# A change to a kernel

A Trainium2 kernel in raw Bass. Each change is traced through the code before it is run; then its result is given, and at the end why.

## The inputs

From the reference program:

~~~python
kernel_name = 'mk_adaln_d2_jaxref_r4_17a8da'
~~~

The reference program's inputs, by name, type and shape:

~~~text
L0_attn_x: float32 [4, 1024, 256]
L0_attn_Wq: float32 [256, 256]
L0_attn_bq: float32 [256]
L0_attn_Wk: float32 [256, 256]
L0_attn_bk: float32 [256]
L0_attn_Wv: float32 [256, 256]
L0_attn_bv: float32 [256]
L0_attn_Wo: float32 [256, 256]
L0_attn_bo: float32 [256]
L0_ffn_gamma_light: float32 [256]
L0_ffn_wq_light: float32 [256, 512]
L0_ffn_wkv_light: float32 [256, 1024]
L0_ffn_wo_light: float32 [512, 256]
L0_ffn_q_routing_token: float32 [256]
L0_ffn_kv_routing_token: float32 [256]
L0_ffn_gamma_heavy: float32 [256]
L0_ffn_wq_heavy: float32 [256, 512]
L0_ffn_wkv_heavy: float32 [1024, 256]
L0_ffn_wo_heavy: float32 [512, 256]
L0_c: float32 [4, 256]
L0_wmod: float32 [256, 1536]
L1_attn_time_decay: float32 [256]
L1_attn_time_mix_k: float32 [256]
L1_attn_time_mix_v: float32 [256]
L1_attn_time_mix_r: float32 [256]
L1_attn_Wk: float32 [256, 256]
L1_attn_Wv: float32 [256, 256]
L1_attn_Wr: float32 [256, 256]
L1_attn_Wo: float32 [256, 256]
L1_ffn_wqkv: float32 [2, 256, 1536]
L1_ffn_q_scale: float32 [2, 64]
L1_ffn_k_scale: float32 [2, 64]
L1_ffn_wo: float32 [2, 512, 256]
L1_ffn_ln_g: float32 [2, 256]
L1_ffn_ln_b: float32 [2, 256]
L1_ffn_w1: float32 [2, 256, 1364]
L1_ffn_b1: float32 [2, 1364]
L1_ffn_w2: float32 [2, 682, 256]
L1_ffn_b2: float32 [2, 256]
L1_c: float32 [4, 256]
L1_wmod: float32 [256, 1536]
~~~

## The kernel

This version passes the check below. Parts that the changes do not touch are left out, as marked.

~~~python
from contextlib import ExitStack
import numpy as np
import concourse.bass as bass
from concourse import mybir
F32 = mybir.dt.float32
BF16 = mybir.dt.bfloat16
I32 = mybir.dt.int32
ACT = mybir.ActivationFunctionType
ALU = mybir.AluOpType
AX_X = mybir.AxisListType.X
P = 128
B, T, D = 4, 1024, 256
DK = D // P
TP = T + 1
NB = 512
NBLK = T // NB
WIN = 128
NW = T // WIN
A_H, A_HD = 16, 16
A_G = 4
HEADS, DH = 8, 64
HID = HEADS * DH
HM = HID // P
NQ, NKV, FETCH = 256, 512, 9.0 / 8.0
# ... lines 25 to 28 left out
LN_EXP = "natural_log_exp_and_others"
LN_EPS = 1e-5
NORM2_MIN = 1e-24
LN2 = float(np.log(2.0))
LN_SHIFT = 20
ONE = 1
def upto(i, per, k):
    return i * per + k
class Chain:
    def __init__(self, eng, sem, i, per):
        self.eng, self.sem, self.i, self.per, self.n = eng, sem, i, per, 0
# ... lines 40 to 47 left out
        self.nc, self.ctx, self.tag, self.sems = nc, ctx, tag, []
    def sb(self, name, shape, dt=F32):
        return self.ctx.enter_context(self.nc.sbuf_tensor(f"{self.tag}_{name}", shape, dt))
    def ps(self, name, shape=(P, 512), dt=F32):
        return self.ctx.enter_context(self.nc.psum_tensor(f"{self.tag}_{name}", list(shape), dt))
    def sem(self, name):
        if not self.sems:
            self.ctx.callback(self.clear)
        self.sems.append(self.nc.alloc_semaphore(f"{self.tag}_{name}"))
        self.nc.sync.sem_inc(self.sems[-1], ONE)
        return self.sems[-1]
# ... lines 59 to 61 left out
def col(b, off, n):
    return bass.ds(b * TP + 1 + off, n)
# ... lines 64 to 72 left out
        s_load, s_exp, s_c, s_mm, s_v, s_zero = (s.sem(x) for x in ("load", "exp", "c", "mm", "v", "zero"))
        MOD = g["MOD"]
# ... lines 75 to 130 left out
        xc, sq, h, hs = (s.sb(n, [P, DK, NB]) for n in ("xc", "sq", "h", "hs"))
        lv, rs, l2, r2 = (s.sb(n, [P, NB]) for n in ("lv", "rs", "l2", "r2"))
        p_mean, p_var, p_nn = s.ps("p_mean"), s.ps("p_var"), s.ps("p_nn")
        s_mean, s_xc, s_sq, s_var, s_rs, s_v, s_a, s_h = (
            s.sem(x) for x in ("mean", "xc", "sq", "var", "rs", "v", "a", "h"))
        s_h2, s_nn, s_n2, s_r2, s_rt, s_st, s_out, s_load, s_y = (
            s.sem(x) for x in ("h2", "nn", "n2", "r2_", "rt", "st", "out", "load", "y"))
        MOD, X, Y = g["MOD"], g["X"], g["Y"]
# ... lines 139 to 234 left out
def split_stage(nc, g, d):
    with ExitStack() as ctx:
        s = Scope(nc, ctx, "sp")
        wqk = s.sb("wqk", [P, DK, 4, P])
        wv = s.sb("wv", [P, DK, D])
        bqk, bv = s.sb("bqk", [P, 4]), s.sb("bv", [P, D])
        xc, sq, hn = (s.sb(n, [P, DK, NB]) for n in ("xc", "sq", "hn"))
        lv, rs = s.sb("lv", [P, NB]), s.sb("rs", [P, NB])
# ... lines 243 to 247 left out
        p_v = [s.ps(f"p_v{k}") for k in range(2)]
# ... lines 249 to 251 left out
        X, MOD = g["X"], g["MOD"]
# ... lines 253 to 257 left out
        with nc.Block() as block:
# ... lines 259 to 332 left out
            def _(dve):
                dve.wait_ge(s_load, ONE + 64)
                dve.wait_ge(s_ini, ONE + 2)
                for b, c, i in blocks(dve):
# ... lines 337 to 342 left out
                    dve.wait_ge(s_rs, ONE + i + 1)
                    for k in range(DK):
                        link(dve.tensor_tensor(xc[:, k, :], xc[:, k, :], rs[:, :], ALU.mult))
                    dve.wait_ge(s_pv, ONE + 2 * i)
# ... lines 347 to 352 left out
                    for x in range(4):
                        dve.wait_ge(s_px, ONE + upto(i, 4, x + 1))
                        dve.tensor_scalar(f[:, x, :], p_x[x][:, :], bqk[:, x:x + 1], float(A_HD) ** -0.5 if x < 2 else 1.0,
                                          ALU.add, ALU.mult).then_inc(s_fe, 1)
                    dve.wait_ge(s_out, ONE + 16 * 28 * i)
                    for n in range(2):
                        dve.wait_ge(s_pv, ONE + upto(i, 2, n + 1))
                        for q in range(2):
                            ins = dve.tensor_tensor(v[:, 2 * n + q, :, 0:A_HD],
                                                    p_v[n][:, q * D:(q + 1) * D].rearrange("p (h e) -> p h e", e=A_HD),
                                                    bv[:, :].rearrange("p (h e) -> p h e", e=A_HD), ALU.add)
                        ins.then_inc(s_ve, 1)
                    dve.wait_ge(s_c1, ONE + i + 1)
                    dve.wait_ge(s_fe, ONE + 4 * i + 4)
                    dve.wait_ge(s_r2, ONE + i)
# ... lines 368 to 374 stand in the diff
    steps = [(n, kt) for n in range(2) for kt in range(4 * n + 4)]
    units = [(t, c, j) for t in range(NT) for c in range(t // 4 + 1) for j in range(4)]
    NS, NU = 4 * len(steps), len(units)
    PER_STEP = -(-NU // (len(steps) - 2))
    with ExitStack() as ctx:
        s = Scope(nc, ctx, "ca")
# ... lines 381 to 383 left out
        mp, nm, m_r = s.sb("mp", [P, NT, 2, 4]), s.sb("nm", [P, NT, 4]), s.sb("m_r", [P, NT, 4])
        n3 = s.sb("n3", [P, NT, 4, 32], BF16)
        mt = s.sb("mt", [P, T], BF16)
        pt = s.sb("pt", [P, 2, 4, 512])
        osb, rden = s.sb("osb", [P, 2, 512]), s.sb("rden", [P, 2, 512])
        mqk, mkq, idb = (s.sb(n, [P, P], BF16) for n in ("mqk", "mkq", "idb"))
        den = s.sb("den", [P, P])
        p_1 = [s.ps(f"p_1{n}") for n in range(2)]
        p_s = [s.ps(f"p_s{n}") for n in range(4)]
        p_o, p_m = s.ps("p_o"), s.ps("p_m")
        names = "load ini lda ldb ldc s1 mxa mxb dv mt me md st ex pv oe dn rd on".split()
        (s_load, s_ini, s_lda, s_ldb, s_ldc, s_s1, s_mxa, s_mxb, s_dv, s_mt, s_me, s_md, s_st, s_ex, s_pv, s_oe, s_dn, s_rd,
         s_on) = (s.sem(x) for x in names)
        s_ld = (s_lda, s_ldb, s_ldc)
        s_mx = (s_mxa, s_mxb)
# ... lines 399 to 405 left out
        with nc.Block() as block:
            @block.sync
            def _(sp):
                for dst, name in ((mqk, "mqk"), (mkq, "mkq"), (idb, "idb"), (den, "den")):
                    sp.dma_start(dst[:, :], d[name]).then_inc(s_load, 16)
                def load(r, u):
# ... lines 412 to 418 left out
                def maxima(r, u):
                    sp.wait_ge(s_me, ONE + r + 1)
                    for j in range(4):
                        sp.dma_start(qs[u][R0:R0 + 3, j, :], mt[32 * j:32 * j + 3, :]).then_inc(s_md, 16)
# ... lines 423 to 425 left out
                def body(r, u):
                    sp.wait_ge(s_pv, ONE + NS * r)
                    load(r + 2, (u + 2) % RING)
                    maxima(r + 1, (u + 1) % RING)
# ... lines 430 to 440 left out
            def _(pool):
# ... lines 442 to 446 left out
                def body(r, i, u, more):
                    for n in range(2):
                        pool.wait_ge(s_rd, ONE + upto(r, 2, n + 1))
                        pool.wait_ge(s_oe, ONE + upto(r, 2, n + 1))
                        pool.tensor_tensor(OA[:, bass.ds(r, 1), n * 512:(n + 1) * 512], osb[:, n:n + 1, :], rden[:, n:n + 1, :],
                                           ALU.mult).then_inc(s_on, 1)
                rounds(pool, body)
            @block.tensor
            def _(pe):
# ... lines 456 to 475 left out
                def scores(r, u, st):
                    n, kt = steps[st]
                    c0 = max(0, kt * P - n * 512)
                    diag = kt * P >= n * 512
                    for j in range(4):
                        pe.wait_ge(s_ex, ONE + upto(r, NS, max(0, 4 * st - 3 + j)))
                        ins = pe.matmul(p_s[j][:, c0:512], ks[u][0:R0 + 3, j, kt * P:(kt + 1) * P],
                                        qs[u][0:R0 + 3, j, n * 512 + c0:(n + 1) * 512], start=True, stop=not diag)
                        if diag:
                            ins = pe.matmul(p_s[j][:, c0:c0 + P], idb[:, :], mkq[:, :], start=False, stop=True)
                        ins.then_inc(s_st, 1)
                def values(r, u, st):
                    n, kt = steps[st]
                    c0 = max(0, kt * P - n * 512)
                    for j in range(4):
                        if j == 0 and kt == 0:
                            pe.wait_ge(s_oe, ONE + upto(r, 2, n))
                        pe.wait_ge(s_ex, ONE + upto(r, NS, 4 * st + j + 1))
                        pe.matmul(p_o[32 * j:32 * j + 32, c0:512], vg[u][:, kt, j, :], pt[:, st % 2, j, c0:512],
                                  start=(kt == 0), stop=(kt == 4 * n + 3), tile_position=(0, 32 * j)).then_inc(s_pv, 1)
                def denominators(r, n):
                    pe.wait_ge(s_oe, ONE + upto(r, 2, n + 1))
# ... lines 498 to 501 left out
                def body(r, i, u, more):
                    pe.wait_ge(s_md, ONE + 64 * (r + 1))
                    done = 0
                    for st in range(len(steps)):
                        scores(r, u, st)
                        if more:
                            upper = min(NU, PER_STEP * (st + 1))
                            for n in range(done, upper):
                                first_pass(r + 1, i + (u + 1) // RING, (u + 1) % RING, n)
                            done = upper
                        if st:
                            values(r, u, st - 1)
                        if st == 6:
                            pe.wait_ge(s_me, ONE + r + 1)
                            pe.wait_ge(s_rd, ONE + 2 * r)
                            denominators(r, 0)
                    values(r, u, len(steps) - 1)
                    pe.wait_ge(s_rd, ONE + 2 * r + 1)
                    if more:
                        turn_maxima(r + 1)
                        pe.wait_ge(s_me, ONE + r + 2)
                    denominators(r, 1)
# ... lines 524 to 530 stand in the diff
                        for j in range(4):
                            act.wait_ge(s_st, ONE + upto(r, NS, 4 * st + j + 1))
                            act.wait_ge(s_pv, ONE + upto(r, NS, max(0, 4 * st - 7 + j)))
                            act.activation(pt[:, st % 2, j, c0:512], p_s[j][:, c0:512], ACT.Exp).then_inc(s_ex, 1)
                rounds(act, body)
            @block.vector
            def _(dve):
                dve.wait_ge(s_ini, ONE + 2 + RING)
                def maximum(r, n):
# ... lines 540 to 542 left out
                    dve.tensor_reduce(mp[:, t, c, j:j + 1], p_1[n % 2][:, 0:c1 - c0], AX_X, ALU.max).then_inc(s_mx[n % 2], 1)
# ... lines 544 to 570 left out
                def body(r, i, u, more):
                    done = 0
                    for st in range(len(steps)):
                        if more:
                            upper = min(NU, PER_STEP * (st + 1))
                            for n in range(done, upper):
                                maximum(r + 1, n)
                            done = upper
                        if st == 4:
                            copy_sums(r, 0)
                        if st == 6:
                            reciprocals(r, 0)
                        if st == len(steps) - 2 and more:
                            split_maxima(r + 1)
                    copy_sums(r, 1)
                    if more:
                        copy_turned(r + 1)
                    reciprocals(r, 1)
                rounds(dve, body)
    with ExitStack() as ctx:
        s = Scope(nc, ctx, "co")
        wo = s.sb("wo", [P, A_G, D])
        bo = s.sb("bo", [P, DK])
        t_ = s.sb("t", [P, DK, NB])
        p_w = [s.ps(f"p_w{k}") for k in range(DK)]
        s_load, s_mm, s_t, s_x = (s.sem(x) for x in ("load", "mm", "t_", "x"))
        X, MOD = g["X"], g["MOD"]
# ... lines 598 to 632 left out
def routing_stage(nc, g, d):
    with ExitStack() as ctx:
        s = Scope(nc, ctx, "ro")
        CH = T // 16
        S, t, e, sc, gt, eq, cs, sel, f, one = (s.sb(n, [P, CH]) for n in "S t e sc gt eq cs sel f one".split())
# ... lines 638 to 640 left out
        mx, u, nm, sm, L, Tt, C, cnt, tk, need = (s.sb(n, [P, 1]) for n in "mx u nm sm L Tt C cnt tk need".split())
        row, row8, rowr = s.sb("row", [1, P]), s.sb("row8", [1, 8]), s.sb("rowr", [1, P])
        slots, fs = s.sb("slots", [8, T]), s.sb("fs", [8, T])
        p_row, p_one, p_t = s.ps("p_row"), s.ps("p_one"), s.ps("p_t")
# ... lines 645 to 648 left out
        with nc.Block() as block:
# ... lines 650 to 704 left out
            def _(dve):
# ... lines 706 to 726 left out
                with dve.Fori(0, NBITS) as i:
# ... lines 728 to 730 left out
                    dve.tensor_scalar(gt[:, :], sc[:, :], C[:, :], 0.0, ALU.is_ge, ALU.add,
                                      accum_out=cnt[:, :]).then_inc(s_bv, 1)
# ... lines 733 to 754 left out
                dve.tensor_tensor(f[:, :], f[:, :], sc[:, :], ALU.add).then_inc(s_fin, 1)
                dve.wait_ge(s_tr, ONE + 1)
                dve.tensor_copy(g["SLOT"][:, :], p_t[:, 0:64]).then_inc(s_low, 1)
                dve.tensor_copy(g["FAC"][:, :], p_t[:, 64:128]).then_inc(s_low, 1)
def window_stage(nc, g, d, tag, local, layer=0):
    with ExitStack() as ctx:
        s = Scope(nc, ctx, tag)
# ... lines 762 to 782 stand in the diff
            mask = s.sb("mask", [P, 5, KW], BF16)
            idb = s.sb("idb", [P, P], BF16)
# ... lines 785 to 802 stand in the diff
                src = d["local"][layer] if local else d["light"]
                for dst, name in ((wq, "wq"), (wk, "wk"), (wv, "wv"), (wo, "wo")):
                    sp.dma_start(dst[:, :, :], src[name].rearrange("(k p) n -> p k n", p=P)).then_inc(s_load, 16)
                sp.dma_start(gam[:, :], src["gam"]).then_inc(s_load, 16)
                if local:
                    sp.dma_start(mask[:, :, :], d["mask"]).then_inc(s_load, 16)
                    sp.dma_start(idb[:, :], d["idb"]).then_inc(s_load, 16)
                    sp.dma_start(tab[:, :, :], d["tab"]).then_inc(s_load, 16)
# ... lines 811 to 995 stand in the diff
        NTL = T // P
        wq, wk, wv = (s.sb(n, [P, DK, HID]) for n in ("wq", "wk", "wv"))
        wo = s.sb("wo", [P, HM, D])
        gam = s.sb("gam", [P, DK])
# ... lines 1000 to 1006 left out
        pr, pt = s.sb("pr", [P, 2, NKV]), s.sb("pt", [P, 2, NKV])
        nm, sm = s.sb("nm", [P, 2]), s.sb("sm", [P, 2])
        os_ = s.sb("os", [P, 2, HM, P])
        rt = s.sb("rt", [P, 2, D])
        sb_, fb = s.sb("sb", [P, T]), s.sb("fb", [P, T])
# ... lines 1012 to 1014 left out
        ps, p_t, p_o, p_f = [s.ps(f"ps{i}") for i in range(2)], s.ps("p_t"), s.ps("p_o"), s.ps("p_f")
        names = "load in tr te oh ga ge f fe pj pe sc mx ex rs pr tp tc o oe r re st x out".split()
        (s_load, s_in, s_tr, s_te, s_oh, s_ga, s_ge, s_f, s_fe, s_pj, s_pe, s_sc, s_mx, s_ex, s_rs, s_pr,
         s_tp, s_tc, s_o, s_oe, s_r, s_re, s_st, s_x, s_out) = (s.sem(x) for x in names)
        X, Y, MOD, SLOT, FAC = g["X"], g["Y"], g["MOD"], g["SLOT"], g["FAC"]
# ... lines 1020 to 1207 left out
        wv, wr, wo = (s.sb(n, [P, DK, D]) for n in ("wv", "wr", "wo"))
        pv = s.sb("pv", [P, 3, DK])
# ... lines 1210 to 1214 left out
        p_v, p_r, p_w = ([s.ps(f"{n}{k}") for k in range(DK)] for n in ("p_v", "p_r", "p_w"))
        names = "load ini d om scan t in v r ve re w oo x".split()
        s_load, s_ini, s_d, s_om, s_scan, s_t, s_in, s_v, s_r, s_ve, s_re, s_w, s_oo, s_x = (s.sem(x) for x in names)
        X, Y, MOD = g["X"], g["Y"], g["MOD"]
# ... lines 1219 to 1308 left out
        xc, sq, hn = (s.sb(n, [P, DK, NB]) for n in ("xc", "sq", "hn"))
        lv, rs = s.sb("lv", [P, NB]), s.sb("rs", [P, NB])
# ... lines 1311 to 1314 left out
        p_w = [s.ps(f"p_w{k}") for k in range(DK)]
        names = "load mean xc sq var rs a v hn a_ ge hh w y".split()
        s_load, s_mean, s_xc, s_sq, s_var, s_rs, s_l, s_v, s_hn, s_a, s_ge, s_hh, s_w, s_y = (s.sem("s" + x) for x in names)
        Y, Z = g["Y"], g["Z"]
# ... lines 1319 to 1394 left out
def output_stage(nc, g, d, out, last=True):
    with ExitStack() as ctx:
        s = Scope(nc, ctx, "out")
        s_x, s_out = s.sem("x"), s.sem("o")
        X, Y, MOD = g["X"], g["Y"], g["MOD"]
        with nc.Block() as block:
# ... lines 1401 to 1411 left out
            def _(sp):
                with sp.Fori(0, B) as b:
                    for k in range(DK):
                        sp.wait_ge(s_x, ONE + upto(b, DK, k + 1))
                        sp.dma_start(out[k * P:(k + 1) * P, bass.ds(b * T, T)], X[:, k, bass.ds(b * T, T)]).then_inc(s_out, 16)
                sp.wait_ge(s_out, ONE + 16 * B * DK)
def build(nc, d, out, stages=99, dump=None):
    with ExitStack() as ctx:
        g = {}
        def keep(name, shape, dt=F32):
            g[name] = ctx.enter_context(nc.sbuf_tensor(f"g_{name}", shape, dt))
# ... lines 1423 to 1427 left out
        for name in ("ones", "ident", "blk64", "rot64"):
            keep(name, [P, P])
        for name in ("s_dram", "slot_dram", "f_dram"):
            g[name] = nc.dram_tensor(name, [2 * B, T], F32, kind="Internal").ap()
        g["part_dram"] = nc.dram_tensor("part_dram", [3, 2, B * A_G, 64, T], BF16, kind="Internal").ap()
        g["v_dram"] = nc.dram_tensor("v_dram", [B * A_G, T // P, P, P], F32, kind="Internal").ap()
        modulation_stage(nc, g, d)
        if stages >= 1:
            with ExitStack() as c1:
# ... lines 1437 to 1443 stand in the diff
            routing_stage(nc, g, d)
            window_stage(nc, g, d, "li", False)
        if stages >= 3:
            routed_stage(nc, g, d)
        if stages >= 4:
# ... lines 1449 to 1455 stand in the diff
                window_stage(nc, g, d, f"lo{layer}", True, layer)
                mlp_stage(nc, g, d, f"ml{layer}", layer)
        output_stage(nc, g, d, out, last=stages >= 5)
def zero_columns(nc, g, name):
    with ExitStack() as ctx:
        s_zero = Scope(nc, ctx, "zc" + name).sem("zero")
        with nc.Block() as block:
            @block.gpsimd
# ... lines 1464 to 1470 stand in the diff
    i = np.arange(P)
    c = {"ones": np.full((P, P), 1.0 / D, np.float32), "ident": np.eye(P, dtype=np.float32)}
    c["blk64"] = (i[:, None] // 64 == i[None, :] // 64).astype(np.float32)
    rot = np.zeros((P, P), np.float32)
    for p in range(P):
        rot[p + 32 if p % 64 < 32 else p - 32, p] = -1.0 if p % 64 < 32 else 1.0
    c["rot64"] = rot
# ... lines 1478 to 1504 left out
    sc = (base[None, :] ** power[:, None]).astype(np.float32)
    sc = np.concatenate([sc, sc], -1)
# ... lines 1507 to 1578 left out
~~~

## The check

Each version is built for the chip and then run in the instruction-level simulator with its race detector on. The run must end, and the outputs must be finite and agree with the reference within bounds. A version can fail by a data race, a semaphore race, a deadlock, NaN or inf, wrong values, a read of memory that it has not written, or a refusal by the build. The simulator fills memory that was never written with NaN and refuses most reads of bytes that still belong to an earlier tile.

## Change 1, to the kernel above

~~~diff
--- before.py
+++ after.py
@@ -368,7 +368,7 @@
                     dve.wait_ge(s_c2, ONE + i)
                     dve.tensor_tensor(r1[:, :, :], f[:, :, :], part[:, 0, :, :], ALU.subtract).then_inc(s_r1, 1)
 def causal_stage(nc, g, d):
-    QP, KP = (0, 0, 1, 0, 1, 2), (0, 1, 0, 2, 1, 0)
+    QP, KP = (2, 1, 0, 1, 0, 0), (0, 1, 2, 0, 1, 0)
     R0 = 6 * A_HD
     NR, RING = B * A_G, 3
     NT = T // P
@@ -524,7 +524,7 @@
                 rounds(pe, body)
             @block.scalar
             def _(act):
-                act.preload_act_table_set(LN_EXP)
+                act.preload_act_table_set("exp_and_others")
                 def body(r, i, u, more):
                     for st, (n, kt) in enumerate(steps):
                         c0 = max(0, kt * P - n * 512)
@@ -762,21 +762,23 @@
         KW = 2 * WIN if local else WIN
         RN = 2 if local else 1
         MH = HM // RN
+        NJ, NE = 2 * RN, 2 * RN * MH
         wq, wk, wv = (s.sb(n, [P, DK, HID]) for n in ("wq", "wk", "wv"))
         wo = s.sb("wo", [P, HM, D])
         gx = s.sb("gx", [P, DK, WIN])
-        qt = s.sb("qt", [P, HM, WIN])
+        qt = s.sb("qt", [P, 2, HM, WIN])
         kt = s.sb("kt", [P, HM, 2, WIN])
         v = s.sb("v", [P, 2, HID])
-        pr = s.sb("pr", [P, 2, MH, KW])
+        pr = s.sb("pr", [P, 2, 2, MH, KW])
         pt = s.sb("pt", [P, 2, 512])
         os_ = s.sb("os", [P, HM, WIN])
-        nm, sm = s.sb("nm", [P, 2, MH]), s.sb("sm", [P, 2, MH])
-        p_p, p_v, p_t, p_o = s.ps("p_p"), s.ps("p_v"), s.ps("p_t"), s.ps("p_o")
+        nm, sm = s.sb("nm", [P, 2, 2, MH]), s.sb("sm", [P, 2, 2, MH])
+        p_q, p_v, p_t, p_o = s.ps("p_q"), s.ps("p_v"), s.ps("p_t"), s.ps("p_o")
         p_s = [s.ps(f"p_s{e}") for e in range(2)]
-        names = "load ini gx pq pk pv qe ke ve sc mx ex rs pr tr te o oe wo out ss ro sq x1 n a rt rn".split()
-        (s_load, s_ini, s_gx, s_pq, s_pk, s_pv, s_qe, s_ke, s_ve, s_sc, s_mx, s_ex, s_rs, s_pr, s_tr, s_te,
-         s_o, s_oe, s_wo, s_out, s_ss, s_ro, s_sq, s_x1, s_n, s_a, s_rt, s_rn) = (s.sem(x) for x in names)
+        names = "load ini gx pq pk pv qe ke ve sc mx ex rs pr tr tea teb o oe wo out ss ro sq x1 n rn a rt ad".split()
+        (s_load, s_ini, s_gx, s_pq, s_pk, s_pv, s_qe, s_ke, s_ve, s_sc, s_mx, s_ex, s_rs, s_pr, s_tr, s_tea, s_teb,
+         s_o, s_oe, s_wo, s_out, s_ss, s_ro, s_sq, s_x1, s_n, s_rn, s_a, s_rt, s_ad) = (s.sem(x) for x in names)
+        s_te = (s_tea, s_teb)
         X, Y, Z, MOD = g["X"], g["Y"], g.get("Z"), g["MOD"]
         if local:
             gam = s.sb("gam", [P, 2])
@@ -785,18 +787,25 @@
             tab = s.sb("tab", [P, 4, T])
             sq, xe, n2, ta, tb = (s.sb(n, [P, 2, 512]) for n in ("sq", "xe", "n2", "ta", "tb"))
             p_ss, p_ro = s.ps("p_ss"), s.ps("p_ro")
-            loads = ((wq, "lwq"), (wk, "lwk"), (wv, "lwv"))
+            p_k, p_w, p_tt = p_q, p_v, (p_t, p_t)
             NLOAD = 8
         else:
             gam = s.sb("gam", [P, DK])
+            p_k, p_w = s.ps("p_k"), p_v
+            p_tt = (p_t, s.ps("p_t2"))
             NLOAD = 5
-        def windows(eng):
+        def windows(eng, body):
+            last = NW // 2 - 1
             with eng.Fori(0, B) as b:
-                with eng.Fori(0, NW // 2) as c:
-                    for u in range(2):
-                        yield b, c, u, b * NW + c * 2 + u
-        def off(c, u):
-            return c * 2 * WIN + u * WIN
+                with eng.Fori(0, last) as c:
+                    body((b, c, 0), b * NW + c * 2, (b, c, 1))
+                    body((b, c, 1), b * NW + c * 2 + 1, (b, c + 1, 0))
+                body((b, last, 0), b * NW + NW - 2, (b, last, 1))
+                body((b, last, 1), b * NW + NW - 1, (b + 1, 0, 0))
+        def off(w):
+            return w[1] * 2 * WIN + w[2] * WIN
+        def halves(t):
+            return t.rearrange("p (m n) -> p m n", m=HM)
         with nc.Block() as block:
             @block.sync
             def _(sp):
@@ -811,185 +820,313 @@
             @block.gpsimd
             def _(pool):
                 pool.wait_ge(s_load, ONE + 16 * NLOAD)
-                pool.memset(kt[:, :, :, :], 0.0).then_inc(s_ini, 1)
+                for buf in (kt, qt):
+                    pool.memset(buf[:, :, :, :], 0.0).then_inc(s_ini, 1)
                 pool.memset(v[:, :, :], 0.0).then_inc(s_ini, 1)
-                pool.wait_ge(s_ini, ONE + 2)
-                for b, c, u, i in windows(pool):
+                pool.wait_ge(s_ini, ONE + 3)
+                def prepare(w, i):
+                    b = w[0]
                     pool.wait_ge(s_pv, ONE + i)
                     for k in range(DK):
                         if local:
-                            ins = pool.tensor_copy(gx[:, k, :], Y[:, k, col(b, off(c, u) - k, WIN)])
+                            ins = pool.tensor_copy(gx[:, k, :], Y[:, k, col(b, off(w) - k, WIN)])
                         else:
-                            ins = pool.tensor_tensor(gx[:, k, :], Y[:, k, col(b, off(c, u), WIN)],
+                            ins = pool.tensor_tensor(gx[:, k, :], Y[:, k, col(b, off(w), WIN)],
                                                      gam[:, k:k + 1].to_broadcast([P, WIN]), ALU.mult)
                     ins.then_inc(s_gx, 1)
                     if local:
                         for x in range(2):
                             pool.wait_ge(s_x1, ONE + upto(i, 2, x + 1))
-                            pool.wait_ge(s_rt, ONE + upto(i, 2, x))
-                            t_ = tab[:, 2 * x:2 * x + 1, bass.ds(c * 2 * WIN + u * WIN, WIN)].to_broadcast([P, HM, WIN])
-                            pool.tensor_tensor(ta[:, x].rearrange("p (m n) -> p m n", m=HM),
-                                               xe[:, x].rearrange("p (m n) -> p m n", m=HM), t_, ALU.mult).then_inc(s_a, 1)
+                            pool.wait_ge(s_ad, ONE + upto(i, 2, x))
+                            t_ = tab[:, 2 * x:2 * x + 1, bass.ds(off(w), WIN)].to_broadcast([P, HM, WIN])
+                            pool.tensor_tensor(halves(ta[:, x]), halves(xe[:, x]), t_, ALU.mult).then_inc(s_a, 1)
+                            pool.wait_ge(s_a, ONE + upto(i, 2, x + 1))
+                            pool.wait_ge(s_rt, ONE + upto(i, 2, x + 1))
+                            pool.wait_ge(s_qe if x == 0 else s_ke, ONE + i)
+                            pool.tensor_tensor(tb[:, x, :], tb[:, x, :], ta[:, x, :], ALU.add).then_inc(s_ad, 1)
+                prepare((0, 0, 0), 0)
+                windows(pool, lambda w, i, nxt: prepare(nxt, i + 1))
             @block.tensor
             def _(pe):
                 pe.wait_ge(s_load, ONE + 16 * NLOAD)
-                pe.wait_ge(s_ini, ONE + 2)
-                for b, c, u, i in windows(pe):
+                pe.wait_ge(s_ini, ONE + 3)
+                def project_q(i):
                     pe.wait_ge(s_gx, ONE + i + 1)
-                    for x, (w, sem) in enumerate(((wq, s_pq), (wk, s_pk))):
-                        pe.wait_ge(s_ke if x == 0 else s_qe, ONE + i + x)
-                        for m in range(HM):
-                            for k in range(DK):
-                                ins = pe.matmul(p_p[:, m * WIN:(m + 1) * WIN], w[:, k, m * P:(m + 1) * P], gx[:, k, :],
-                                                start=(k == 0), stop=(k == DK - 1))
-                        ins.then_inc(sem, 1)
-                        if local:
-                            pe.wait_ge(s_sq, ONE + upto(i, 2, x + 1))
-                            pe.matmul(p_ss[:, :], g["blk64"][:, :], sq[:, x, :], start=True, stop=True).then_inc(s_ss, 1)
-                            pe.wait_ge(s_x1, ONE + upto(i, 2, x + 1))
-                            pe.matmul(p_ro[:, :], g["rot64"][:, :], xe[:, x, :], start=True, stop=True).then_inc(s_ro, 1)
-                    pe.wait_ge(s_out, ONE + i)
+                    pe.wait_ge(s_x1 if local else s_qe, ONE + (2 * i if local else i))
+                    for m in range(HM):
+                        for k in range(DK):
+                            ins = pe.matmul(p_q[:, m * WIN:(m + 1) * WIN], wq[:, k, m * P:(m + 1) * P], gx[:, k, :],
+                                            start=(k == 0), stop=(k == DK - 1))
+                    ins.then_inc(s_pq, 1)
+                def project_k(i):
+                    pe.wait_ge(s_x1 if local else s_ke, ONE + (2 * i + 1 if local else i))
+                    for m in range(HM):
+                        for k in range(DK):
+                            ins = pe.matmul(p_k[:, m * WIN:(m + 1) * WIN], wk[:, k, m * P:(m + 1) * P], gx[:, k, :],
+                                            start=(k == 0), stop=(k == DK - 1))
+                    ins.then_inc(s_pk, 1)
+                def project_v(i, older=True):
+                    pe.wait_ge(s_ve, ONE + i)
+                    pe.wait_ge(s_out, ONE + (i - 1 if older else 0))
                     for k in range(DK):
                         ins = pe.matmul(p_v[:, :], gx[:, k, :], wv[:, k, :], start=(k == 0), stop=(k == DK - 1))
                     ins.then_inc(s_pv, 1)
-                    pe.wait_ge(s_qe, ONE + i + 1)
-                    pe.wait_ge(s_ke, ONE + i + 1)
-                    for r in range(RN):
-                        for e in range(2):
-                            pe.wait_ge(s_ex, ONE + upto(i, 8, 8 // RN * r))
-                            rows = slice(64 * e, 64 * e + 64)
-                            for mi in range(MH):
-                                m = r * MH + mi
-                                out = p_s[e][:, mi * KW:(mi + 1) * KW]
-                                if local:
-                                    mk = mask[:, bass.ds(c, 1), :] if u == 0 else mask[:, 4, :]
-                                    pe.matmul(out, idb[:, :], mk, start=True, stop=False)
-                                    ins = pe.matmul(out, qt[rows, m, :], kt[rows, m, :, :], start=False, stop=True)
-                                else:
-                                    ins = pe.matmul(out, qt[rows, m, :], kt[rows, m, 0, :], start=True, stop=True)
-                            ins.then_inc(s_sc, 1)
-                        for e in range(2):
-                            j = 2 * r + e
-                            pe.wait_ge(s_pr, ONE + upto(i, 2 * RN, j + 1))
-                            pe.wait_ge(s_te, ONE + upto(i, 2 * RN, j))
-                            flat = pr[:, e, :, :].rearrange("p m n -> p (m n)")
-                            for x in range(4):
-                                ins = pe.transpose(p_t[:, x * P:(x + 1) * P], flat[:, x * P:(x + 1) * P], g["ident"][:, :])
-                            ins.then_inc(s_tr, 1)
-                            pe.wait_ge(s_te, ONE + upto(i, 2 * RN, j + 1))
-                            if j == 0:
-                                pe.wait_ge(s_ve, ONE + i + 1)
-                                pe.wait_ge(s_oe, ONE + i)
-                            for mi in range(MH):
-                                m = r * MH + mi
-                                h = 2 * m + e
-                                for x in range(KW // P):
-                                    ins = pe.matmul(p_o[64 * e:64 * e + 64, m * WIN:(m + 1) * WIN],
-                                                    v[:, x, h * DH:(h + 1) * DH],
-                                                    pt[:, j % 2, (mi * (KW // P) + x) * P:(mi * (KW // P) + x + 1) * P],
-                                                    start=(x == 0), stop=(x == KW // P - 1), tile_position=(0, 64 * e))
-                            ins.then_inc(s_o, 1)
+                def squares(i, x):
+                    pe.wait_ge(s_sq, ONE + upto(i, 2, x + 1))
+                    pe.wait_ge(s_n, ONE + upto(i, 2, x))
+                    pe.matmul(p_ss[:, :], g["blk64"][:, :], sq[:, x, :], start=True, stop=True).then_inc(s_ss, 1)
+                def turn(i, x):
+                    pe.wait_ge(s_x1, ONE + upto(i, 2, x + 1))
+                    pe.wait_ge(s_rt, ONE + upto(i, 2, x))
+                    pe.matmul(p_ro[:, :], g["rot64"][:, :], xe[:, x, :], start=True, stop=True).then_inc(s_ro, 1)
+                def scores(w, i, r):
+                    if r == 0:
+                        pe.wait_ge(s_qe, ONE + i + 1)
+                        pe.wait_ge(s_ke, ONE + i + 1)
+                    for e in range(2):
+                        pe.wait_ge(s_ex, ONE + upto(i, NE, ((r - 1) * 2 + e + 1) * MH if r else 0))
+                        for mi in range(MH):
+                            m = r * MH + mi
+                            out = p_s[e][:, mi * KW:(mi + 1) * KW]
+                            if local:
+                                mk = mask[:, 4, :] if w[2] else mask[:, w[1], :] if isinstance(w[1], int) else mask[:, bass.ds(w[1], 1), :]
+                                pe.matmul(out, idb[:, :], mk, start=True, stop=False)
+                                ins = pe.matmul(out, qt[:, e, m, :], kt[:, m, :, :], start=False, stop=True)
+                            else:
+                                ins = pe.matmul(out, qt[:, e, m, :], kt[:, m, 0, :], start=True, stop=True)
+                        ins.then_inc(s_sc, 1)
+                def transposes(i, j):
+                    r, e = j // 2, j % 2
+                    pe.wait_ge(s_pr, ONE + upto(i, NJ, j + 1))
+                    if local:
+                        pe.wait_ge(s_te[1 - e], ONE + upto(i, RN, (j + 1) // 2))
+                    else:
+                        pe.wait_ge(s_te[e], ONE + i)
+                    flat = pr[:, r, e, :, :].rearrange("p m n -> p (m n)")
+                    for x in range(4):
+                        ins = pe.transpose(p_tt[e][:, x * P:(x + 1) * P], flat[:, x * P:(x + 1) * P], g["ident"][:, :])
+                    ins.then_inc(s_tr, 1)
+                def values(w, i, j):
+                    r, e = j // 2, j % 2
+                    pe.wait_ge(s_te[e], ONE + upto(i, RN, r + 1))
+                    if j == 0:
+                        pe.wait_ge(s_ve, ONE + i + 1)
+                        pe.wait_ge(s_oe, ONE + i)
+                    for mi in range(MH):
+                        m = r * MH + mi
+                        h = 2 * m + e
+                        for x in range(KW // P):
+                            ins = pe.matmul(p_o[64 * e:64 * e + 64, m * WIN:(m + 1) * WIN],
+                                            v[:, x if local else w[2], h * DH:(h + 1) * DH],
+                                            pt[:, e, (mi * (KW // P) + x) * P:(mi * (KW // P) + x + 1) * P],
+                                            start=(x == 0), stop=(x == KW // P - 1), tile_position=(0, 64 * e))
+                    ins.then_inc(s_o, 1)
+                def output(i):
                     pe.wait_ge(s_oe, ONE + i + 1)
+                    pe.wait_ge(s_ve, ONE + i + 2)
                     for n in range(DK):
                         for k in range(HM):
-                            ins = pe.matmul(p_v[:, n * WIN:(n + 1) * WIN], wo[:, k, n * P:(n + 1) * P], os_[:, k, :],
+                            ins = pe.matmul(p_w[:, n * WIN:(n + 1) * WIN], wo[:, k, n * P:(n + 1) * P], os_[:, k, :],
                                             start=(k == 0), stop=(k == HM - 1))
                     ins.then_inc(s_wo, 1)
+                def body(w, i, nxt):
+                    n = i + 1
+                    project_q(n)
+                    if local:
+                        scores(w, i, 1)
+                        transposes(i, 0)
+                        squares(n, 0)
+                        project_k(n)
+                        values(w, i, 0)
+                        transposes(i, 1)
+                        turn(n, 0)
+                        squares(n, 1)
+                        values(w, i, 1)
+                        transposes(i, 2)
+                        turn(n, 1)
+                        values(w, i, 2)
+                        transposes(i, 3)
+                        project_v(n)
+                        values(w, i, 3)
+                    else:
+                        project_k(n)
+                        project_v(n)
+                        for j in range(2):
+                            transposes(i, j)
+                        for j in range(2):
+                            values(w, i, j)
+                    scores(nxt, n, 0)
+                    output(i)
+                project_q(0)
+                if local:
+                    squares(0, 0)
+                    turn(0, 0)
+                project_k(0)
+                if local:
+                    squares(0, 1)
+                    turn(0, 1)
+                project_v(0, older=False)
+                scores((0, 0, 0), 0, 0)
+                windows(pe, body)
             @block.scalar
             def _(act):
-                act.preload_act_table_set(LN_EXP)
+                act.preload_act_table_set(LN_EXP if local else "exp_and_others")
                 act.wait_ge(s_load, ONE + 16 * NLOAD)
-                act.wait_ge(s_ini, ONE + 2)
-                for b, c, u, i in windows(act):
-                    slot = u if local else 0
+                act.wait_ge(s_ini, ONE + 3)
+                def square(i, x):
+                    act.wait_ge(s_pq if x == 0 else s_pk, ONE + i + 1)
+                    act.wait_ge(s_ss, ONE + 2 * i)
+                    act.activation(sq[:, x, :], (p_q, p_k)[x][:, :], ACT.Square).then_inc(s_sq, 1)
+                def scaled(i, x):
+                    act.wait_ge(s_ad, ONE + 2 * i)
+                    act.wait_ge(s_ro, ONE + 2 * i)
+                    act.activation(xe[:, x, :], (p_q, p_k)[x][:, :], ACT.Copy, scale=gam[:, x:x + 1]).then_inc(s_x1, 1)
+                def roots(i, x):
+                    act.wait_ge(s_n, ONE + upto(i, 2, x + 1))
+                    act.activation(n2[:, x, :], n2[:, x, :], ACT.Ln, scale=float(2 ** LN_SHIFT)).then_inc(s_rn, 1)
+                    act.wait_ge(s_rn, ONE + upto(i, 4, 2 * x + 1))
+                    act.activation(n2[:, x, :], n2[:, x, :], ACT.Exp, scale=-0.5, bias=g["bias"][:, 1:2]).then_inc(s_rn, 1)
+                def queries(i):
+                    act.wait_ge(s_pq, ONE + i + 1)
+                    act.wait_ge(s_sc, ONE + NJ * i)
+                    for e in range(2):
+                        rows = slice(64 * e, 64 * e + 64)
+                        ins = act.activation(qt[rows, e, :, :].rearrange("p m n -> p (m n)"), p_q[rows, :], ACT.Copy,
+                                             scale=float(DH) ** -0.5)
+                    ins.then_inc(s_qe, 1)
+                def value_copy(w, i):
+                    act.wait_ge(s_pv, ONE + i + 1)
+                    act.wait_ge(s_o, ONE + NJ * i)
+                    act.activation(v[:, w[2], :], p_v[:, :], ACT.Copy).then_inc(s_ve, 1)
+                def exps(i, r, e):
+                    j = 2 * r + e
+                    act.wait_ge(s_mx, ONE + upto(i, NJ, j + 1))
+                    act.wait_ge(s_tr, ONE + NJ * i)
+                    for mi in range(MH):
+                        act.activation(pr[:, r, e, mi, :], p_s[e][:, mi * KW:(mi + 1) * KW], ACT.Exp,
+                                       bias=nm[:, r, e, mi:mi + 1], accum_out=sm[:, r, e, mi:mi + 1]).then_inc(s_ex, 1)
+                def turned(i, j):
+                    act.wait_ge(s_tr, ONE + upto(i, NJ, j + 1))
+                    act.wait_ge(s_o, ONE + upto(i, NJ, max(0, j - 1)))
+                    act.activation(pt[:, 1, :], p_tt[1][:, :], ACT.Copy).then_inc(s_te[1], 1)
+                def body(w, i, nxt):
+                    n = i + 1
+                    exps(i, 0, 0)
+                    exps(i, 0, 1)
                     if local:
-                        for x in range(2):
-                            act.wait_ge(s_pq if x == 0 else s_pk, ONE + i + 1)
-                            act.wait_ge(s_ss, ONE + upto(i, 2, x))
-                            act.activation(sq[:, x, :], p_p[:, :], ACT.Square).then_inc(s_sq, 1)
-                            act.wait_ge(s_a, ONE + upto(i, 2, x))
-                            act.activation(xe[:, x, :], p_p[:, :], ACT.Copy, scale=gam[:, x:x + 1]).then_inc(s_x1, 1)
-                            act.wait_ge(s_n, ONE + upto(i, 2, x + 1))
-                            act.activation(n2[:, x, :], n2[:, x, :], ACT.Ln, scale=float(2 ** LN_SHIFT)).then_inc(s_rn, 1)
-                            act.wait_ge(s_rn, ONE + upto(i, 4, 2 * x + 1))
-                            act.activation(n2[:, x, :], n2[:, x, :], ACT.Exp, scale=-0.5,
-                                           bias=g["bias"][:, 2 - x:3 - x]).then_inc(s_rn, 1)
+                        square(n, 0)
+                        scaled(n, 0)
+                        exps(i, 1, 0)
+                        exps(i, 1, 1)
+                        square(n, 1)
+                        turned(i, 1)
+                        scaled(n, 1)
+                        roots(n, 0)
+                        roots(n, 1)
+                        turned(i, 3)
                     else:
-                        act.wait_ge(s_pq, ONE + i + 1)
-                        act.wait_ge(s_sc, ONE + 2 * RN * i)
-                        act.activation(qt[:, :, :].rearrange("p m n -> p (m n)"), p_p[:, :], ACT.Copy,
-                                       scale=float(DH) ** -0.5).then_inc(s_qe, 1)
-                    act.wait_ge(s_pv, ONE + i + 1)
-                    act.wait_ge(s_o, ONE + 2 * RN * i)
-                    act.activation(v[:, slot, :], p_v[:, :], ACT.Copy).then_inc(s_ve, 1)
-                    for r in range(RN):
-                        for e in range(2):
-                            j = 2 * r + e
-                            act.wait_ge(s_mx, ONE + upto(i, 2 * RN, j + 1))
-                            act.wait_ge(s_tr, ONE + (upto(i, 2 * RN, max(j - 1, 0)) if j < 2 else upto(i, 2 * RN, j - 1)))
-                            for mi in range(MH):
-                                act.activation(pr[:, e, mi, :], p_s[e][:, mi * KW:(mi + 1) * KW], ACT.Exp,
-                                               bias=nm[:, e, mi:mi + 1], accum_out=sm[:, e, mi:mi + 1]).then_inc(s_ex, 1)
-                    act.wait_ge(s_o, ONE + upto(i, 2 * RN, 2 * RN))
+                        queries(n)
+                        turned(i, 1)
+                    act.wait_ge(s_o, ONE + upto(i, NJ, NJ))
                     act.wait_ge(s_wo, ONE + i)
                     act.activation(os_[:, :, :].rearrange("p m n -> p (m n)"), p_o[:, :], ACT.Copy).then_inc(s_oe, 1)
+                    value_copy(nxt, n)
+                if local:
+                    for x in range(2):
+                        square(0, x)
+                        scaled(0, x)
+                        roots(0, x)
+                else:
+                    queries(0)
+                value_copy((0, 0, 0), 0)
+                windows(act, body)
             @block.vector
             def _(dve):
                 dve.wait_ge(s_load, ONE + 16 * NLOAD)
-                dve.wait_ge(s_ini, ONE + 2)
-                for b, c, u, i in windows(dve):
-                    slot = u if local else 0
-                    if local:
-                        for x in range(2):
-                            dve.wait_ge(s_ss, ONE + upto(i, 2, x + 1))
-                            dve.tensor_scalar(n2[:, x, :], p_ss[:, :], NORM2_MIN, None, ALU.max).then_inc(s_n, 1)
-                            dve.wait_ge(s_ro, ONE + upto(i, 2, x + 1))
-                            t_ = tab[:, 2 * x + 1:2 * x + 2, bass.ds(c * 2 * WIN + u * WIN, WIN)].to_broadcast([P, HM, WIN])
-                            dve.tensor_tensor(tb[:, x].rearrange("p (m n) -> p m n", m=HM),
-                                              p_ro[:, :].rearrange("p (m n) -> p m n", m=HM), t_, ALU.mult).then_inc(s_rt, 1)
-                            dve.wait_ge(s_rt, ONE + upto(i, 2, x + 1))
-                            dve.wait_ge(s_a, ONE + upto(i, 2, x + 1))
-                            dve.tensor_tensor(tb[:, x, :], tb[:, x, :], ta[:, x, :], ALU.add).then_inc(s_rs, 1)
-                            dve.wait_ge(s_rs, ONE + upto(i, 2 + 2 * RN, x + 1))
-                            dve.wait_ge(s_rn, ONE + upto(i, 4, 2 * x + 2))
-                            dst = qt[:, :, :] if x == 0 else kt[:, :, slot, :]
-                            dve.tensor_tensor(dst, tb[:, x].rearrange("p (m n) -> p m n", m=HM),
-                                              n2[:, x].rearrange("p (m n) -> p m n", m=HM),
-                                              ALU.mult).then_inc(s_qe if x == 0 else s_ke, 1)
+                dve.wait_ge(s_ini, ONE + 3)
+                def norms(i, x):
+                    dve.wait_ge(s_ss, ONE + upto(i, 2, x + 1))
+                    dve.wait_ge(s_qe if x == 0 else s_ke, ONE + i)
+                    dve.tensor_scalar(n2[:, x, :], p_ss[:, :], NORM2_MIN, None, ALU.max).then_inc(s_n, 1)
+                def rotated(w, i, x):
+                    dve.wait_ge(s_ro, ONE + upto(i, 2, x + 1))
+                    dve.wait_ge(s_qe if x == 0 else s_ke, ONE + i)
+                    t_ = tab[:, 2 * x + 1:2 * x + 2, bass.ds(off(w), WIN)].to_broadcast([P, HM, WIN])
+                    dve.tensor_tensor(halves(tb[:, x]), halves(p_ro[:, :]), t_, ALU.mult).then_inc(s_rt, 1)
+                def finish(w, i, x):
+                    dve.wait_ge(s_ad, ONE + upto(i, 2, x + 1))
+                    dve.wait_ge(s_rn, ONE + upto(i, 4, 2 * x + 2))
+                    dve.wait_ge(s_sc, ONE + NJ * i)
+                    if x == 0:
+                        for e in range(2):
+                            rows = slice(64 * e, 64 * e + 64)
+                            ins = dve.scalar_tensor_tensor(qt[rows, e, :, :], halves(tb[rows, 0]), 8.0, halves(n2[rows, 0]),
+                                                           ALU.mult, ALU.mult)
+                        ins.then_inc(s_qe, 1)
                     else:
-                        dve.wait_ge(s_pk, ONE + i + 1)
-                        dve.wait_ge(s_sc, ONE + 2 * RN * i)
-                        dve.tensor_copy(kt[:, :, 0, :], p_p[:, :].rearrange("p (m n) -> p m n", m=HM)).then_inc(s_ke, 1)
-                    for r in range(RN):
-                        for e in range(2):
-                            j = 2 * r + e
-                            dve.wait_ge(s_sc, ONE + upto(i, 2 * RN, j + 1))
-                            dve.wait_ge(s_ex, ONE + upto(i, 8, max(0, (j - 1) * MH)))
-                            dve.tensor_reduce(nm[:, e, :], p_s[e][:, :].rearrange("p (m n) -> p m n", m=MH), AX_X,
-                                              ALU.max, negate=True).then_inc(s_mx, 1)
-                        for e in range(2):
-                            j = 2 * r + e
-                            dve.wait_ge(s_ex, ONE + upto(i, 8, (j + 1) * MH))
-                            dve.reciprocal(sm[:, e, :], sm[:, e, :]).then_inc(s_rs, 1)
-                            dve.wait_ge(s_rs, ONE + (upto(i, (2 if local else 0) + 2 * RN, (2 if local else 0) + j + 1)))
-                            dve.tensor_tensor(pr[:, e, :, :], pr[:, e, :, :],
-                                              sm[:, e, :].rearrange("p (m o) -> p m o", o=1).to_broadcast([P, MH, KW]),
-                                              ALU.mult).then_inc(s_pr, 1)
-                        for e in range(2):
-                            j = 2 * r + e
-                            dve.wait_ge(s_tr, ONE + upto(i, 2 * RN, j + 1))
-                            dve.wait_ge(s_o, ONE + upto(i, 2 * RN, max(0, j - 1)))
-                            dve.tensor_copy(pt[:, j % 2, :], p_t[:, :]).then_inc(s_te, 1)
+                        dve.tensor_tensor(kt[:, :, w[2], :], halves(tb[:, 1]), halves(n2[:, 1]), ALU.mult).then_inc(s_ke, 1)
+                def keys(i):
+                    dve.wait_ge(s_pk, ONE + i + 1)
+                    dve.wait_ge(s_sc, ONE + NJ * i)
+                    dve.tensor_copy(kt[:, :, 0, :], halves(p_k[:, :])).then_inc(s_ke, 1)
+                def maxima(i, r):
+                    for e in range(2):
+                        dve.wait_ge(s_sc, ONE + upto(i, NJ, 2 * r + e + 1))
+                        dve.tensor_reduce(nm[:, r, e, :], p_s[e][:, :].rearrange("p (m n) -> p m n", m=MH), AX_X,
+                                          ALU.max, negate=True).then_inc(s_mx, 1)
+                def normalise(i, r):
+                    for e in range(2):
+                        j = 2 * r + e
+                        dve.wait_ge(s_ex, ONE + upto(i, NE, (j + 1) * MH))
+                        dve.reciprocal(sm[:, r, e, :], sm[:, r, e, :]).then_inc(s_rs, 1)
+                        dve.wait_ge(s_rs, ONE + upto(i, NJ, j + 1))
+                        dve.tensor_tensor(pr[:, r, e, :, :], pr[:, r, e, :, :],
+                                          sm[:, r, e, :].rearrange("p (m o) -> p m o", o=1).to_broadcast([P, MH, KW]),
+                                          ALU.mult).then_inc(s_pr, 1)
+                def turned(i, j):
+                    dve.wait_ge(s_tr, ONE + upto(i, NJ, j + 1))
+                    dve.wait_ge(s_o, ONE + upto(i, NJ, max(0, j - 1)))
+                    dve.tensor_copy(pt[:, 0, :], p_tt[0][:, :]).then_inc(s_te[0], 1)
+                def add(w, i):
+                    b = w[0]
                     dve.wait_ge(s_wo, ONE + i + 1)
                     if local:
-                        dve.tensor_tensor(Z[:, :, col(b, off(c, u), WIN)], Y[:, :, col(b, off(c, u), WIN)],
-                                          p_v[:, 0:DK * WIN].rearrange("p (n t) -> p n t", n=DK), ALU.add).then_inc(s_out, 1)
+                        dve.tensor_tensor(Z[:, :, col(b, off(w), WIN)], Y[:, :, col(b, off(w), WIN)],
+                                          p_w[:, 0:DK * WIN].rearrange("p (n t) -> p n t", n=DK), ALU.add).then_inc(s_out, 1)
                     else:
                         for n in range(DK):
-                            x = X[:, n, bass.ds(b * T + off(c, u), WIN)]
-                            ins = dve.scalar_tensor_tensor(x, p_v[:, n * WIN:(n + 1) * WIN], MOD[:, 0, bass.ds(b, 1), 10 + n],
+                            x = X[:, n, bass.ds(b * T + off(w), WIN)]
+                            ins = dve.scalar_tensor_tensor(x, p_w[:, n * WIN:(n + 1) * WIN], MOD[:, 0, bass.ds(b, 1), 10 + n],
                                                            x, ALU.mult, ALU.add)
                         ins.then_inc(s_out, 1)
+                def body(w, i, nxt):
+                    n = i + 1
+                    normalise(i, 0)
+                    if local:
+                        maxima(i, 1)
+                        turned(i, 0)
+                        norms(n, 0)
+                        normalise(i, 1)
+                        rotated(nxt, n, 0)
+                        norms(n, 1)
+                        turned(i, 2)
+                        rotated(nxt, n, 1)
+                        finish(nxt, n, 0)
+                        finish(nxt, n, 1)
+                    else:
+                        keys(n)
+                        turned(i, 0)
+                    maxima(n, 0)
+                    add(w, i)
+                if local:
+                    for x in range(2):
+                        norms(0, x)
+                        rotated((0, 0, 0), 0, x)
+                        finish((0, 0, 0), 0, x)
+                else:
+                    keys(0)
+                maxima(0, 0)
+                windows(dve, body)
 def routed_stage(nc, g, d):
     with ExitStack() as ctx:
         s = Scope(nc, ctx, "rt")
@@ -1437,7 +1574,7 @@
                 g["OA"] = c1.enter_context(nc.sbuf_tensor("g_OA", [P, A_G * B, T], F32))
                 split_stage(nc, g, d)
                 causal_stage(nc, g, d)
-        keep("Y", [P, DK, B * TP])
+        keep("Y", [P, DK, B * TP + WIN + 1])
         zero_columns(nc, g, "Y")
         if stages >= 2:
             norm_stage(nc, g, d, "n1", 0, 1, route=True)
@@ -1449,7 +1586,7 @@
             norm_stage(nc, g, d, "n2", 1, 0)
             mixing_stage(nc, g, d)
         if stages >= 5:
-            g["Z"] = ctx.enter_context(nc.sbuf_tensor("g_Z2", [P, DK, B * TP], F32))
+            g["Z"] = ctx.enter_context(nc.sbuf_tensor("g_Z2", [P, DK, B * TP + WIN + 1], F32))
             zero_columns(nc, g, "Z")
             norm_stage(nc, g, d, "n3", 1, 1)
             for layer in range(2):
@@ -1464,7 +1601,8 @@
             def _(pool):
                 for b in range(B):
                     pool.memset(g[name][:, :, b * TP:b * TP + 1], 0.0).then_inc(s_zero, 1)
-                pool.wait_ge(s_zero, ONE + B)
+                pool.memset(g[name][:, :, B * TP:], 0.0).then_inc(s_zero, 1)
+                pool.wait_ge(s_zero, ONE + B + 1)
 def constants():
     def bf(v):
         return (np.ascontiguousarray(v, np.float32).view(np.uint32) >> 16).astype(np.uint16)
~~~

### Trace

1. The diff, in order:
 - `QP, KP`: order of six split pairs in the causal stage. Causal `act`: table set becomes `"exp_and_others"`.
 - `window_stage` buffers: `qt` gains a half axis and `pr`, `nm`, `sm` an `r` axis. `p_p` becomes `p_q`, with `p_k`, `p_w`, `p_tt` as aliases or new banks. `s_te` is split; `s_ad` is new.
 - `windows` calls a body with the current and next window.
 - Pool: memsets `qt`, prepares one window ahead, takes over the `tb` add.
 - PE, ACT, DVE: prologue plus a body that overlaps window i with n = i+1.
 - `Y`, `Z` grow by WIN+1 columns; `zero_columns` clears them.

2. Are the six pairs unchanged? Old: (0,0),(0,1),(1,0),(0,2),(1,1),(2,0). New: (2,0),(1,1),(0,2),(1,0),(0,1),(0,0). It is the same set reversed, so the row sum is the same apart from fp32 order. How `first_pass` slices the rows is left out. `scores` uses all rows `0:R0 + 3`.

3. Are the table sets sufficient? The causal body printed uses Exp only. The non-local window uses Exp and Copy. The Trainium skill (ScalarE page) says cheap functions such as copy are in every set. Local keeps `LN_EXP`. This closes.

4. Do PSUM banks fit? Local: p_q, p_v, p_t, p_o, two p_s, p_ss, p_ro = 8. Non-local: p_q, p_v, p_t, p_o, two p_s, p_k, p_t2 = 8. Both equal the eight banks. SBUF growth is 2 KiB for qt, 4 KiB for pr and 1032 bytes each for Y and Z; the total cannot be formed.

5. Do names and semaphores line up? There are 30 names and 30 targets, in the same order, including `tea teb` and `n rn a rt ad`. Beyond SP's `sem_inc` of `ONE`, each has at most one incrementing engine in a given build: `s_qe` is DVE in local and ACT in non-local. No wait can be met by two sources.

6. Indices past the end? The last call is w = (3,3,1), i = 31, nxt = (4,0,0). `col(4, 0, 128)` spans 4101 to 4228; with k = 1 it spans 4100 to 4227. The width is 4100+129 = 4229, and `memset(g[name][:, :, B * TP:], 0.0)` covers 4100 on, with the wait raised to B+1 = 5. In the Fori, c runs 0..2, so c+1 ≤ 3 against five mask entries; `tab` ends at 768+256 = 1024. `add` uses the current w only, so MOD and X stay at b ≤ 3. The phantom window 32 is never written out.

7. Does `qt` hold written bytes? ACT or DVE writes rows 0-63 for e = 0 and 64-127 for e = 1; the other halves come from the memset, and `s_ini` ≥ ONE+3 is waited on by every engine that touches them. The full contraction with `kt` adds zeros. In `scalar_tensor_tensor` both SBUF inputs start at the same row, so one quadrant.

8. Does the query scale survive? Bias column `2 - x` was 2 for q and is now 1, with a factor 8.0 in `finish`. The bias contents are left out. sqrt(DH) = 8 fits a q-only factor formerly in column 2; the printed lines do not contradict it.

9. Local p_q shared by q and k: `project_k(n)` waits s_x1 ≥ 2n+1, after ACT read the bank in `scaled(n, 0)`; `squares(n, 0)`, earlier on PE, waited for the Square. `project_q(n)` waits s_x1 ≥ 2n. No overlap.

10. Local p_t shared by DVE and ACT copies. With i = 0: j=0 waits teb ≥ 0, j=1 tea ≥ 1, j=2 teb ≥ 1, j=3 tea ≥ 2. With i = 1: teb ≥ 2, tea ≥ 3, teb ≥ 3, tea ≥ 4. Each is exactly the previous copy. The buffers `pt[:, e]` wait s_o at j-1, which covers values(i, j-2). Closed.

11. p_v carries values and output. `project_v(n)` waits s_out ≥ n-1 = i, so add(i-1) has read it, and s_ve ≥ n. `output(i)` waits s_ve ≥ i+2, so `value_copy(nxt, n)` has read it. First trip: project_v(0) waits 0, output(0) waits s_ve ≥ 2, met by value_copy of window 1.

12. p_s and statistics. Local NE = 8, MH = 2: scores(i,1) waits s_ex ≥ 8i+2 and 8i+4; scores(n,0) waits 8n. `maxima` reads before the Exp, which waits s_mx. pr[r,e] and sm are rewritten after s_tr ≥ 4i, past their transposes. nm[r] is rewritten only behind an s_sc that stands behind the old Exps. Non-local NE = 8, NJ = 2: scores(n,0) waits 8n as well.

13. Rotary buffers. `rotated` and `norms` wait s_qe/s_ke ≥ i, the previous finish, before touching tb and n2. `scaled` waits s_ad and s_ro ≥ 2i before overwriting xe. `ta` waits s_ad ≥ 2i+x. sq waits s_ss ≥ 2i; p_ss and p_ro wait s_n and s_rt at 2i+x. The Pool add waits both s_a and s_rt. kt and qt wait s_sc ≥ 4n; v waits s_o ≥ 4n.

14. Deadlock in the local body? PE scores(i,1) frees DVE maxima(i,1), hence turned(0) and values(0). ACT square(n,0) and scaled(n,0) come before exps(i,1), and need only project_q(n) and the finished window i. squares(n,1) needs square(n,1), after exps(i,1), met by maxima(i,1), and norms(n,0), met by squares(n,0). transposes(2) needs normalise(i,1), which follows norms(n,0). turn(n,1) needs rotated(n,0), met by turn(n,0), and scaled(n,1), after turned(1). ACT turned(3) follows roots(n,1), which needs norms(n,1), met by squares(n,1). scores(n,0) needs both finishes, fed by Pool after turn(n,1). Then output(i), and DVE maxima(n,0) precedes add(i). The chain advances.

15. Prologue: project_q(0), squares, turn, project_k(0) need s_x1 ≥ 1, s_n ≥ 1, s_rt ≥ 1, each supplied by the x = 0 trip on ACT and DVE; Pool add(0,0) needs s_a 1 and s_rt 1. finish(0,0) needs s_ad 1 and s_rn 2. Non-local: queries(0), keys(0), project_v(0), scores, with no back edge. In its body PE projects window n before the transposes; queries(n-1) and keys(n-1) have run. Last trip: s_ve = 33 is reached by value_copy for n = 32, and s_sc for window 32 feeds maxima(32,0); nothing is left waiting.

16. Weighing: no printed line gives a fault. Residual doubt lies in left-out lines: first-pass rows, the bias column, other uses of the wider Y, and SBUF room. The riskiest new access is output(i) into p_v, shared with the next window's values; `pe.wait_ge(s_ve, ONE + i + 2)` closes it. The forecast is a pass.

Verdict before the run: it passes the check (chance of passing: 82 in 100).

### Result

The version passed the check.

## Why change 1 passed

A near version failed with a data race:

~~~text
PsumBankConflict: PSUM bank conflict (core 0): PE WRITE(li_p_v) and the earlier Activation READ(li_p_v) both use PSUM bank 1, partitions 0-31, and nothing orders them: the earlier instruction is Activation instruction #983 and engine PE is only synchronized with Activation instructions through #982.
Prior Instruction I-6289 : ACT Activation wait:S[li_o]>=1 out=[dt.float32@li_v_set:[[1024, 128], [1, 512]]] in=[dt.float32@li_p_v_set:[[512, 128], [1, 512]], 0, 1, 0] func=ActivationFunctionType.Copy  update:S[li_ve]++1
[cut]
~~~

From that version to this one:

~~~diff
--- before.py
+++ after.py
@@ -867,4 +867,5 @@
                     ins.then_inc(s_pk, 1)
                 def project_v(i, older=True):
+                    pe.wait_ge(s_ve, ONE + i)
                     pe.wait_ge(s_out, ONE + (i - 1 if older else 0))
                     for k in range(DK):
~~~

The place most easily broken is PSUM tensor `p_v` in the non-local window. It holds `project_v`'s result until `value_copy` reads it, then `output`'s, since `p_w` is `p_v`.

In `body` for window 0 PE issues `project_v(1)` before any `values` or `output`. Its `s_out` wait is `ONE + 0`. `project_q(1)` waits for `queries(0)`, which ACT issues before `value_copy((0, 0, 0), 0)`. Only `pe.wait_ge(s_ve, ONE + i)`, here `ONE + 1`, orders PE after that copy.

The near version lacks this line. Its message names a PE write of `li_p_v` against ACT's Copy from `li_p_v` into `li_v`, with `li_o>=1` and `li_ve++1`: that is `value_copy` for window 0. PE synchronized only through #982, likely the `queries(0)` activation.

Later trips were already covered: `output(i - 1)` waits `s_ve` at `i + 1` ahead of `project_v(i + 1)`. In the local window `values(w, i, 0)` waits for it first. The kernel before the change waited `s_out` at `ONE + i`, a full window back.

The deciding rule is the message's: two engines on one PSUM bank and partitions need an order. The PSUM skill page agrees, per bank and quadrant.

On a chip. No chip run of this version is shown, and a pass in the simulator leaves that open.

The trace in hindsight. The forecast was right. Step 11 decided it: it counts `s_ve` ≥ n for `project_v(n)` and finds the bank free. Its first-trip check uses `project_v(0)` and `output(0)`, and skips `project_v(1)`, the one call where that wait stands alone. Step 16 then names `output(i)` as the riskiest access instead.



Steps 2, 8 and the SBUF total in step 4 rested on left-out lines; step 8's reading of the bias column was a guess. The pass settles, for the simulator and these inputs, that there was room, that the factor 8.0 agrees with the bias, and that the pair order agrees with `first_pass`.

To carry over. When a loop is pipelined one window ahead and a PSUM bank has two uses, trace the first body trip after the prologue: a wait that later trips inherit from an earlier call on the same engine may not exist there yet.
